# A change to a kernel

A Trainium2 kernel in Tile for eight cores. Each change is traced through the code before it is run; then its result is given, and at the end why.

## The inputs

From the reference program:

~~~python
kernel_name = 'mk_conv_seq_d1_conv_nchw256_124839'
_drawn_inputs = setup_float32
def setup_float32(seed: int = 0):
    np.random.seed(seed)
    _w = jnp.asarray
    def _rec_inputs():
        import jax
        import jax.numpy as jnp
        _gk = jax.random.key(0)
        x = 7.22e-05 + 1 * jax.random.normal(jax.random.fold_in(_gk, 1), (32, 256, 32, 32), jnp.float32)
        return x
    x = _rec_inputs()
    def _L0_conv_setup():
        import jax, jax.numpy as jnp
        import numpy as np
        EPS = 1e-05
        GROUPS = 8
        def group_norm(x, w, b):
            B, C, H, W = x.shape
            xg = x.reshape(B, GROUPS, C // GROUPS, H, W)
            mu = xg.mean(axis=(2, 3, 4), keepdims=True)
            var = xg.var(axis=(2, 3, 4), keepdims=True)
            xn = ((xg - mu) * jax.lax.rsqrt(var + EPS)).reshape(B, C, H, W)
            return xn * w[None, :, None, None] + b[None, :, None, None]
        key = jax.random.key(0)
        ks = jax.random.split(key, 6)
        B, C, H, W = (32, 256, 32, 32)
        x = jax.random.normal(ks[0], (B, C, H, W), dtype=jnp.float32)
        norm_w = jnp.ones((C,), dtype=jnp.float32)
        norm_b = jnp.zeros((C,), dtype=jnp.float32)
        qkv_w = jax.random.normal(ks[1], (3 * C, C), dtype=jnp.float32) * C ** (-0.5)
        proj_w = jax.random.normal(ks[2], (C, C), dtype=jnp.float32) * C ** (-0.5)
        proj_b = jnp.zeros((C,), dtype=jnp.float32)
        return {'x': x, 'norm_w': norm_w, 'norm_b': norm_b, 'qkv_w': qkv_w, 'proj_w': proj_w, 'proj_b': proj_b}
    _L0_conv_all = _L0_conv_setup()
    _L0_conv_in = {k: v for k, v in _L0_conv_all.items() if k in ('norm_w', 'norm_b', 'qkv_w', 'proj_w', 'proj_b', )}
    del _L0_conv_all
    return {
        "x": x,
        "L0_conv_norm_w": _L0_conv_in["norm_w"],
        "L0_conv_norm_b": _L0_conv_in["norm_b"],
        "L0_conv_qkv_w": _L0_conv_in["qkv_w"],
        "L0_conv_proj_w": _L0_conv_in["proj_w"],
        "L0_conv_proj_b": _L0_conv_in["proj_b"],
    }
def setup_float32(seed=0):
    import zlib
    import numpy as np
    out = dict(_drawn_inputs(seed))
    spreads = {'L0_conv_norm_w': (1.0, 0.2), 'L0_conv_norm_b': (0.0, 0.1), 'L0_conv_proj_b': (0.0, 0.1)}
    factors = {}
    for name, (base, spread) in spreads.items():
        noise = np.random.default_rng([zlib.crc32(name.encode()), seed]).standard_normal(out[name].shape)
        drawn = base * np.exp(spread * noise) if base else spread * noise
        out[name] = jnp.asarray(drawn.astype(out[name].dtype))
    for name, factor in factors.items():
        out[name] = (out[name] * factor).astype(out[name].dtype)
    return out
def setup_inputs():
    return {k: jnp.asarray(v).astype(jnp.bfloat16) for k, v in setup_float32(0).items()}
~~~

## The kernel

This version passes the check below.

~~~python
import concourse.bass as bass
import concourse.tile as tile
from concourse import mybir
from concourse.kernels.custom_comms.operand import get_peer_info
from concourse.kernels.custom_comms.mesh import tile_mesh_allgather_device
from concourse.libnrt import ArmIdentity
BF16 = mybir.dt.bfloat16
F32 = mybir.dt.float32
I32 = mybir.dt.int32
ALU = mybir.AluOpType
ACT = mybir.ActivationFunctionType
ENG = mybir.EngineType
AX = mybir.AxisListType
NCORES = 8
C = 256
N = 1024
NIMG = 4
NH = 2
HN = N // NH
CT = 2
MT = N // 128
NS = MT // 2
EPS = 1e-5
SPLIT = (4, 5, 6, 7, 8, 9)
Z_HI = 2.0 ** 60
Z_LO = 2.0 ** -44
Z_MIN = 2.0 ** -64
Z_UNIT = 2.0 ** -20
SAFE = 72.0
def input_shard_spec():
    return {"x": (("core_a", "core_b", "hbm"), None, None, None)}
def _phys_of_logical():
    return {ArmIdentity(k, n=128).logical: ArmIdentity(k, n=128).pa for k in range(128)}
def kernel(tc, ins, outs):
    nc = tc.nc
    x, out = ins["x"], outs[0]
    xv = x.rearrange("b (t p) h w -> b p t (h w)", p=128)
    xd = x.rearrange("b (t p) h w -> b t p (h w)", p=128)
    ov = out.rearrange("b (t p) h w -> b p t (h w)", p=128)
    orv = out.rearrange("(r i) (t p) h w -> i t p r (h w)", p=128, i=NIMG)
    phys = _phys_of_logical()
    blocks = [(i, h, 0, HN) for i in range(NIMG - 1) for h in range(NH)]
    blocks += [(NIMG - 1, h, q0, HN // 2) for h in range(NH) for q0 in (0, HN // 2)]
    NB = len(blocks)
    chunks = [(b, 0, CT) for b in range(NB) if b not in SPLIT]
    chunks += [(b, c2, 1) for b in SPLIT for c2 in range(CT)]
    chunks.sort()
    chunk_of = {(b, c0 + cn - 1): k for k, (b, c0, cn) in enumerate(chunks)}
    with (
        tc.sbuf_pool(name="const", bufs=1) as const,
        tc.sbuf_pool(name="xs", bufs=NIMG) as xs,
        tc.sbuf_pool(name="work", bufs=2) as work,
        tc.sbuf_pool(name="small", bufs=2) as small,
        tc.psum_pool(name="ps_s", bufs=2) as ps_s,
        tc.psum_pool(name="ps_o", bufs=2) as ps_o,
        tc.psum_pool(name="ps_g", bufs=2) as ps_g,
    ):
        recv = const.tile([128, NCORES - 1, NIMG, NH, CT, HN], BF16, name="recv")
        every = const.tile([128, NCORES, 1], F32, name="every")
        bad = const.tile([128, 1], F32, name="bad")
        with (
            tc.collective(
                replica_groups=[list(range(NCORES))], shared_outs=[recv[:], every[:]],
                sems=len(chunks) + 2
            ) as cc,
            tc.manual_schedule(engines={ENG.PE, ENG.DVE, ENG.Activation, ENG.SP, ENG.Pool}),
        ):
            xt = [xs.tile([128, NH, CT, HN], BF16, name="xt") for _ in range(NIMG)]
            wqkv = const.tile([128, 6, C], BF16, name="wqkv")
            wqkv_v = ins["L0_conv_qkv_w"].rearrange("(t p) c -> p t c", p=128)
            wp = const.tile([128, CT, C], BF16, name="wp")
            vecs = const.tile([128, 3, CT], BF16, name="vecs")
            def load_x(eng, i, h):
                eng.dma_start(out=xt[i][:, h], in_=xv[i][:, :, h * HN:(h + 1) * HN])
            nc.scalar.preload_act_table_set("natural_log_exp_and_others")
            for h in range(NH):
                for ct in range(CT):
                    nc.sync.dma_start(out=xt[0][:, h, ct], in_=xv[0][:, ct, h * HN:(h + 1) * HN])
            nc.sync.dma_start(out=wqkv[:, 0:4, :], in_=wqkv_v[:, 0:4, :])
            for k, nm in enumerate(("L0_conv_norm_w", "L0_conv_norm_b", "L0_conv_proj_b")):
                nc.sync.dma_start(
                    out=vecs[:, k, :], in_=ins[nm].rearrange("(t p) -> p t", p=128))
            nc.sync.dma_start(
                out=wp[:], in_=ins["L0_conv_proj_w"].rearrange("(t p) c -> p t c", p=128))
            nc.sync.dma_start(out=wqkv[:, 4:6, :], in_=wqkv_v[:, 4:6, :])
            for i in range(1, NIMG):
                for h in range(NH):
                    load_x(nc.sync, i, h)
            ones = const.tile([128, 512], BF16, name="ones")
            nc.vector.memset(ones[:], 1.0)
            ident = const.tile([128, 128], BF16, name="ident")
            nc.gpsimd.memset(ident[:], 0.0)
            nc.gpsimd.affine_select(
                out=ident[:], in_=ident[:], compare_op=ALU.not_equal, fill=1.0, base=0,
                pattern=[[-1, 128]], channel_multiplier=1)
            gmat = const.tile([128, 128], F32, name="gmat")
            nc.vector.memset(gmat[:], 0.0)
            for g in range(4):
                nc.vector.memset(gmat[32 * g:32 * g + 32, 32 * g:32 * g + 32], 1.0 / 64.0)
            gmatb = const.tile([128, 128], BF16, name="gmatb")
            nc.vector.tensor_copy(gmatb[:], gmat[:])
            mhalf = const.tile([128, CT], F32, name="mhalf")
            nc.vector.memset(mhalf[:], -0.5)
            zlim = const.tile([128, 2], F32, name="zlim")
            nc.gpsimd.memset(zlim[:, 0:1], -Z_HI * Z_UNIT)
            nc.gpsimd.memset(zlim[:, 1:2], Z_LO * Z_UNIT)
            zmin = const.tile([128, 1], F32, name="zmin")
            nc.gpsimd.memset(zmin[:], Z_MIN)
            eps = const.tile([128, 1], F32, name="eps")
            nc.gpsimd.memset(eps[:], EPS)
            vecf = const.tile([128, 3, CT], F32, name="vecf")
            def warm(k):
                ps = ps_s.tile([128, 2, HN], F32, name="s")
                for _ in range(k):
                    nc.tensor.matmul(ps[:, 0, :], ones[:, :128], ones[:], start=True, stop=True)
            hs, gs, vs, norms = {}, {}, {}, {}
            def norm_stats(i, h, cts=range(CT)):
                if i not in norms:
                    norms[i] = {"st": small.tile([128, NH, CT, 6], F32, name="st"),
                                "mv": small.tile([128, NH, CT, 2], F32, name="mv")}
                for ct in cts:
                    nc.vector.bn_stats(norms[i]["st"][:, h, ct, :], xt[i][:, h, ct, :])
            def norm_stats_act(i, h, ct):
                mv = norms[i]["mv"]
                junk = small.tile([128, HN], BF16, name="junk")
                nc.scalar.activation(junk[:], xt[i][:, h, ct, :], ACT.Square, scale=HN ** -0.5,
                                     accum_out=mv[:, h, ct, 1:2])
                nc.scalar.activation(junk[:], xt[i][:, h, ct, :], ACT.Identity, scale=1.0 / HN,
                                     accum_out=mv[:, h, ct, 0:1])
            def norm_aggr(h, ct):
                nc.vector.bn_aggr(norms[0]["mv"][:, h, ct], norms[0]["st"][:, h, ct])
            def norm_second(h, ct):
                mv = norms[0]["mv"][:, h, ct]
                nc.vector.scalar_tensor_tensor(mv[:, 1:2], mv[:, 0:1], mv[:, 0:1], mv[:, 1:2],
                                               ALU.mult, ALU.add)
            def norm_pre(i, eng, split=False):
                st = norms[i]["st"][:].rearrange("p h t s -> p (h t) s")
                mv = norms[i]["mv"][:].rearrange("p h t s -> p (h t) s")
                for k in range(NH * CT):
                    nc.vector.bn_aggr(mv[:, k, :], st[:, k])
                sq = small.tile([128, NH * CT], F32, name="sq")
                eng.tensor_tensor(sq[:], mv[:, :, 0], mv[:, :, 0], ALU.mult)
                eng.tensor_tensor(mv[:, :, 1], mv[:, :, 1], sq[:], ALU.add)
                mv = norms[i]["mv"]
                eng.tensor_tensor(mv[:, 0], mv[:, 0], mv[:, 1], ALU.add)
                if split:
                    s3 = small.tile([128, 3, CT, 2], BF16, name="s3")
                    eng.tensor_copy(s3[:, 0], mv[:, 0])
                    for k in range(2):
                        eng.tensor_tensor(mv[:, k + 1 & 1], mv[:, k], s3[:, k], ALU.subtract)
                        eng.tensor_copy(s3[:, k + 1], mv[:, k + 1 & 1])
                    norms[i]["s3"] = s3
            def norm_mm(i, halves=1, spare=False):
                if "s3" in norms[i]:
                    ps = (ps_o.tile([128, 3, CT, 2], F32, name="po") if spare else
                          ps_g.tile([128, 3, CT, 2], F32, name="ps"))
                    nc.tensor.matmul(ps[:].rearrange("p k t s -> p (k t s)"), gmatb[:],
                                     norms[i]["s3"][:].rearrange("p k t s -> p (k t s)"),
                                     start=True, stop=True)
                    norms[i]["ps"] = ps
                    return
                ps = ps_g.tile([128, CT, 2], F32, name="ps")
                for h in range(halves):
                    nc.tensor.matmul(ps[:].rearrange("p t s -> p (t s)"), gmat[:],
                                     norms[i]["mv"][:, h].rearrange("p t s -> p (t s)"),
                                     start=h == 0, stop=h == halves - 1)
                norms[i]["ps"] = ps
            def norm_post(i, eng):
                gm = small.tile([128, CT, 2], F32, name="gm")
                if "s3" in norms[i]:
                    gm3 = small.tile([128, 3, CT, 2], F32, name="gm3")
                    nc.scalar.copy(gm3[:], norms[i]["ps"][:])
                    eng.tensor_tensor(gm[:], gm3[:, 1], gm3[:, 2], ALU.add)
                    eng.tensor_tensor(gm[:], gm[:], gm3[:, 0], ALU.add)
                else:
                    nc.scalar.copy(gm[:], norms[i]["ps"][:])
                var = small.tile([128, CT], F32, name="var")
                eng.tensor_tensor(var[:], gm[:, :, 0], gm[:, :, 0], ALU.mult)
                eng.tensor_tensor(var[:], gm[:, :, 1], var[:], ALU.subtract)
                eng.tensor_scalar(var[:], var[:], 0.0, EPS, ALU.max, ALU.add)
                rstd = small.tile([128, CT], F32, name="rstd")
                nc.gpsimd.tensor_tensor(rstd[:], var[:], mhalf[:], ALU.pow)
                ab = small.tile([128, 2, CT], F32, name="ab")
                eng.tensor_tensor(ab[:, 0], rstd[:], vecf[:, 0], ALU.mult)
                eng.tensor_tensor(ab[:, 1], gm[:, :, 0], ab[:, 0], ALU.mult)
                eng.tensor_tensor(ab[:, 1], vecf[:, 1], ab[:, 1], ALU.subtract)
                norms[i]["ab"] = ab
                hs[i] = work.tile([128, CT, N], BF16, name="h_sb")
            def norm_post_first():
                gp = norms[0]["ps"]
                var = small.tile([128, CT], F32, name="var")
                sq = small.tile([128, CT], F32, name="sqm")
                nc.scalar.activation(sq[:], gp[:, :, 0], ACT.Square)
                nc.vector.tensor_tensor(var[:], gp[:, :, 1], sq[:], ALU.subtract)
                nc.vector.tensor_scalar(var[:], var[:], 0.0, None, ALU.max)
                lnv = small.tile([128, CT], F32, name="lnv")
                nc.scalar.activation(lnv[:], var[:], ACT.Ln, bias=eps[:])
                rstd = small.tile([128, CT], F32, name="rstd")
                nc.scalar.activation(rstd[:], lnv[:], ACT.Exp, scale=-0.5)
                mw = small.tile([128, CT], F32, name="mw")
                nc.vector.scalar_tensor_tensor(mw[:], gp[:, :, 0], -1.0, vecf[:, 0], ALU.mult,
                                               ALU.mult)
                nc.vector.tensor_copy(msb[:].rearrange("p t c -> p (t c)"), mps[:])
                ab = small.tile([128, 2, CT], F32, name="ab")
                nc.vector.tensor_tensor(ab[:, 0], rstd[:], vecf[:, 0], ALU.mult)
                for ct in range(CT):
                    nc.vector.scalar_tensor_tensor(
                        ab[:, 1, ct:ct + 1], mw[:, ct:ct + 1], rstd[:, ct:ct + 1],
                        vecf[:, 1, ct:ct + 1], ALU.mult, ALU.add)
                norms[0]["ab"] = ab
                hs[0] = work.tile([128, CT, N], BF16, name="h_sb")
            def norm_apply(i, ct, halves, on_act=False):
                ab = norms[i]["ab"]
                h0, h1 = halves
                o = hs[i][:, ct, h0 * HN:h1 * HN].rearrange("p (h n) -> p h n", h=h1 - h0)
                if on_act:
                    nc.scalar.activation(o, xt[i][:, h0:h1, ct, :], ACT.Identity,
                                         scale=ab[:, 0, ct:ct + 1], bias=ab[:, 1, ct:ct + 1])
                else:
                    nc.vector.tensor_scalar(o, xt[i][:, h0:h1, ct, :], ab[:, 0, ct:ct + 1],
                                            ab[:, 1, ct:ct + 1], ALU.mult, ALU.add)
            def gproj(i, k, evac, spare=False):
                if k == 0:
                    gs[i] = work.tile([128, CT, N], BF16, name="g_sb")
                h, c2 = divmod(k, CT)
                ps = (ps_o.tile([128, 512], F32, name="po") if spare else
                      ps_g.tile([128, 512], F32, name="ps"))
                for ct in range(CT):
                    nc.tensor.matmul(ps[:], msb[:, ct, c2 * 128:(c2 + 1) * 128],
                                     hs[i][:, ct, h * HN:(h + 1) * HN],
                                     start=ct == 0, stop=ct == 1)
                evac(gs[i][:, c2, h * HN:(h + 1) * HN], ps[:])
            def vproj(i, k, evac):
                if k == 0:
                    vs[i] = work.tile([128, MT, C], BF16, name="v_sb")
                ps = ps_g.tile([128, 512], F32, name="ps")
                for q in range(2):
                    mt = 2 * k + q
                    for ct in range(CT):
                        nc.tensor.matmul(ps[:, q * C:(q + 1) * C],
                                         hs[i][:, ct, mt * 128:(mt + 1) * 128],
                                         wvp[:, ct, :], start=ct == 0, stop=ct == 1)
                evac(vs[i][:, 2 * k:2 * k + 2, :].rearrange("p m c -> p (m c)"), ps[:])
            pts, pss, rzs, pzs, pos = {}, {}, {}, {}, {}
            def cols(b):
                i, h, q0, w = blocks[b]
                return i, h, slice(q0, q0 + w), w, 1024 // w
            def wide(dt, k, w, size, name):
                t = work.tile([128, size], dt, name=name)
                return t[:, :k * w].rearrange("p (k w) -> p k w", w=w)
            def scores(b, j, split=1):
                i, h, qs, w, kt = cols(b)
                if j == 0:
                    pts[b] = wide(BF16, MT, w, MT * HN, "pt")
                pt = pts[b]
                ps = ps_s.tile([128, kt, w], F32, name="s")
                for k in range(kt):
                    mt = kt * j + k
                    for ct in range(CT):
                        nc.tensor.matmul(ps[:, k, :], hs[i][:, ct, mt * 128:(mt + 1) * 128],
                                         gs[i][:, ct, h * HN + qs.start:h * HN + qs.stop],
                                         start=ct == 0, stop=ct == 1)
                n = kt // split
                for k in range(0, kt, n):
                    nc.scalar.activation(pt[:, kt * j + k:kt * j + k + n, :], ps[:, k:k + n],
                                         ACT.Exp, scale=C ** -0.5, bias=shift[:])
            def tree(b, kt, name="s1"):
                while kt > 1:
                    kt //= 2
                    w = cols(b)[3]
                    s1 = wide(BF16, kt, w, HN, name)
                    nc.vector.tensor_tensor(s1[:], pss[b][:, 0:kt], pss[b][:, kt:2 * kt], ALU.add)
                    pss[b] = s1
            def keysum(b, j):
                w, kt = cols(b)[3:]
                pt = pts[b]
                if kt == NS:
                    first = pss.get(b)
                    pss[b] = pt[:, kt * j:kt * (j + 1)]
                    tree(b, kt, "s0" if j == 0 else "s1")
                    if j == 1:
                        both = wide(BF16, 1, w, w, "s2")
                        nc.vector.tensor_tensor(both, first[:], pss[b][:], ALU.add)
                        pss[b] = both
                    return
                if j == 1:
                    pss[b] = wide(BF16, kt, w, N, "sm")
                    nc.vector.tensor_tensor(pss[b][:], pt[:, 0:kt], pt[:, kt:2 * kt], ALU.add)
                elif j > 1:
                    nc.vector.tensor_tensor(pss[b][:], pss[b][:], pt[:, kt * j:kt * (j + 1)],
                                            ALU.add)
                if kt * (j + 1) == MT:
                    tree(b, kt)
            zbad = const.tile([128, NB, 2], F32, name="zbad")
            def zcheck(b):
                pz = pzs[b]
                for k in range(2):
                    junk = small.tile([128, HN], BF16, name="zjunk")
                    nc.scalar.activation(junk[:, :pz.shape[-1]], pz[:], ACT.Relu,
                                         scale=(1.0 - 2.0 * k) * Z_UNIT, bias=zlim[:, k:k + 1],
                                         accum_out=zbad[:, b, k:k + 1])
            def zsum(b, more=(), check=True):
                w = cols(b)[3]
                pz = ps_g.tile([128, w], F32, name="ps")
                parts = [*more, pss[b][:, 0]]
                for k, part in enumerate(parts):
                    nc.tensor.matmul(pz[:], ones[:, :128], part, start=k == 0,
                                     stop=k == len(parts) - 1)
                lz = wide(F32, 1, w, HN, "lz")[:, 0]
                nc.scalar.activation(lz, pz[:], ACT.Ln, bias=zmin[:])
                rz = wide(F32, 1, w, HN, "rz")[:, 0]
                nc.scalar.activation(rz, lz, ACT.Exp, scale=-1.0)
                rzs[b] = rz
                pzs[b] = pz
                if check:
                    zcheck(b)
            def pv(b, c2, m0, m1):
                i, h, qs, w, kt = cols(b)
                if m0 == 0:
                    pos[b, c2] = ps_o.tile([128, w], F32, name="po")
                for mt in range(m0, m1):
                    nc.tensor.matmul(pos[b, c2][:], vs[i][:, mt, c2 * 128:(c2 + 1) * 128],
                                     pts[b][:, mt, :], start=mt == 0, stop=mt == MT - 1)
            ts = {}
            def scaled(b, c2):
                w = cols(b)[3]
                last = b >= NB - 2
                t = wide(BF16 if last else F32, 1, w, w if last else HN, "tb" if last else "t")[:, 0]
                nc.vector.tensor_tensor(t, pos[b, c2][:], rzs[b], ALU.mult)
                ts[b, c2] = t
            def residual(b, c2):
                i, h, qs, w, kt = cols(b)
                t = ts[b, c2]
                o = xt[i][:, h, c2, qs]
                if b < NB - 2:
                    nc.vector.scalar_tensor_tensor(o, t, vecf[:, 2, c2:c2 + 1], o, ALU.add, ALU.add)
                else:
                    nc.vector.tensor_tensor(o, t, xpb[:, c2, qs], ALU.add)
                k = chunk_of.get((b, c2))
                if (b, c2) == (NB - 2, 0):
                    send(k, pulls=())
                elif (b, c2) == (NB - 2, 1):
                    send(k, pulls=(chunk_of[b, 0], k), before=lambda: own_store(b, 1, nc.sync))
                elif k is not None:
                    send(k)
            def finish(b, c2):
                scaled(b, c2)
                residual(b, c2)
            def own_store(b, c2, eng=nc.scalar):
                i, h, qs, w, kt = cols(b)
                eng.dma_start(out=ov[i][:, c2, h * HN + qs.start:h * HN + qs.stop],
                                    in_=xt[i][:, h, c2, qs])
            sent = cc.sems[len(chunks) + 1]
            def sends_done():
                for arm in tc.SwitchCoreId([ENG.Pool], n=128):
                    rank = arm.logical % NCORES
                    if rank != 0:
                        p = get_peer_info(arm.pa, phys[arm.logical - rank])
                        cc.wait_inc(sent, len(chunks) * bin(p.peer_dma_mask).count("1"),
                                    acquire_for_writing=[t[:] for t in xt], block_collective=True)
            def send(k, pulls=None, before=None):
                pulls = (k,) if pulls is None else pulls
                b, c0, cn = chunks[k]
                i, h, qs, w, kt = cols(b)
                cs = slice(c0, c0 + cn)
                for arm in tc.SwitchCoreId([ENG.Pool] + [ENG.SP] * (len(pulls) > 0), n=128):
                    rank = arm.logical % NCORES
                    dst = phys[arm.logical - rank]
                    if rank != 0:
                        p = get_peer_info(arm.pa, dst)
                        cc.remote_dma(
                            recv[:, rank - 1, i, h, cs, qs], xt[i][:, h, cs, qs], remote_sem=cc.sems[k],
                            local_sem=sent, pid=p.peer_pid, routing_id=p.peer_routing_id,
                            dma_engine_mask=p.peer_dma_mask)
                    elif pulls:
                        inc = sum(
                            bin(get_peer_info(phys[arm.logical + r], dst).peer_dma_mask).count("1")
                            for r in range(1, NCORES))
                        if k == 0:
                            cc.wait_entry_barrier(synchronizes=[])
                        if before:
                            before()
                        for l in pulls:
                            pull(l, inc)
            def pull(k, inc):
                b, c0, cn = chunks[k]
                i, h, qs, w, kt = cols(b)
                cs = slice(c0, c0 + cn)
                ohs = slice(h * HN + qs.start, h * HN + qs.stop)
                if b < NB - 2:
                    nc.sync.dma_start(out=ov[i][:, cs, ohs], in_=xt[i][:, h, cs, qs])
                cc.wait_inc(cc.sems[k], inc, acquire=[recv[:, :, i, h, cs, qs]])
                for c2 in range(c0, c0 + cn):
                    nc.sync.dma_start(out=orv[i, c2][:, 1:, ohs], in_=recv[:, :, i, h, c2, qs])
            act_evac = nc.scalar.copy
            dve_evac = nc.vector.tensor_copy
            warm(9)
            norm_stats(0, 0)
            norm_stats_act(0, 1, 0)
            norm_aggr(0, 0)
            norm_aggr(0, 1)
            sq = small.tile([128, CT], F32, name="sq")
            mv = norms[0]["mv"][:, 0]
            nc.gpsimd.tensor_tensor(sq[:], mv[:, :, 0], mv[:, :, 0], ALU.mult)
            nc.gpsimd.tensor_tensor(mv[:, :, 1], mv[:, :, 1], sq[:], ALU.add)
            norm_stats(0, 1, (1,))
            norm_aggr(1, 1)
            norm_second(1, 1)
            norm_mm(0, NH)
            msb = const.tile([128, CT, C], BF16, name="msb")
            mps = ps_o.tile([128, 512], F32, name="po")
            for ct in range(CT):
                for ot in range(CT):
                    nc.tensor.matmul(mps[:, ct * C:(ct + 1) * C],
                                     wqkv[:, ot, ct * 128:(ct + 1) * 128],
                                     wqkv[:, 2 + ot, :], start=ot == 0, stop=ot == 1)
            nc.vector.tensor_copy(vecf[:], vecs[:])
            norm_post_first()
            power = const.tile([128, CT], BF16, name="power")
            sqs = const.tile([128, 2, CT], F32, name="sqs")
            nc.gpsimd.tensor_tensor(sqs[:], vecf[:, 0:2], vecf[:, 0:2], ALU.mult)
            nc.gpsimd.tensor_tensor(power[:], sqs[:, 0], sqs[:, 1], ALU.add)
            wpt = const.tile([128, CT, C], BF16, name="wpt")
            pt_ = ps_g.tile([128, 1024], BF16, name="ps")
            for ot in range(CT):
                for c2 in range(CT):
                    nc.tensor.transpose(pt_[:, (2 * ot + c2) * 128:(2 * ot + c2 + 1) * 128],
                                        wp[:, c2, ot * 128:(ot + 1) * 128], ident[:])
            nc.scalar.copy(wpt[:].rearrange("p t c -> p (t c)"), pt_[:, :512])
            warm(5)
            norm_apply(0, 0, (0, 1))
            norm_apply(0, 1, (0, 1))
            norm_apply(0, 0, (1, 2), on_act=True)
            norm_apply(0, 1, (1, 2))
            m2 = const.tile([128, CT, C], BF16, name="m2")
            nc.scalar.activation(m2[:].rearrange("p t c -> p (t c)"), mps[:], ACT.Square)
            for k in range(2):
                gproj(0, k, act_evac if k % 2 else dve_evac)
            spread = ps_s.tile([128, 2, HN], F32, name="s")
            for c2 in range(CT):
                for ct in range(CT):
                    nc.tensor.matmul(spread[:, 0, c2:c2 + 1], m2[:, ct, c2 * 128:(c2 + 1) * 128],
                                     power[:, ct:ct + 1], start=ct == 0, stop=ct == 1)
            wvp = const.tile([128, CT, C], BF16, name="wvp")
            ps = ps_o.tile([128, 512], F32, name="po")
            for ct in range(CT):
                for ot in range(CT):
                    nc.tensor.matmul(ps[:, ct * C:(ct + 1) * C],
                                     wqkv[:, 4 + ot, ct * 128:(ct + 1) * 128],
                                     wpt[:, ot, :], start=ot == 0, stop=ot == 1)
            nc.scalar.copy(wvp[:].rearrange("p t c -> p (t c)"), ps[:])
            part = const.tile([128, CT], BF16, name="part")
            nc.vector.tensor_tensor(part[:], spread[:, 0, 0:CT], power[:], ALU.mult)
            gproj(0, 2, dve_evac)
            for c2 in range(CT):
                nc.tensor.matmul(spread[:, 1, 0:1], ones[:, :128], part[:, c2:c2 + 1],
                                 start=c2 == 0, stop=c2 == 1)
            shift = const.tile([128, 1], F32, name="shift")
            lns = const.tile([128, 1], F32, name="lns")
            nc.scalar.activation(lns[:], spread[:, 1, 0:1], ACT.Ln, bias=eps[:])
            nc.scalar.activation(shift[:], lns[:], ACT.Exp, scale=0.5)
            nc.gpsimd.tensor_scalar(shift[:], shift[:], -1.0, SAFE, ALU.mult, ALU.add)
            nc.gpsimd.tensor_scalar(shift[:], shift[:], 0.0, None, ALU.min)
            gproj(0, 3, act_evac, spare=True)
            xpb = const.tile([128, CT, HN], BF16, name="xpb")
            for b in range(NB - 1):
                i, h, qs, w, kt = cols(b)
                ns = MT // kt
                nxt = i + 1
                first = h == 0 and qs.start == 0
                for j in range(ns):
                    scores(b, j)
                    if first and nxt < NIMG and b > 0 and j == 0:
                        norm_mm(nxt)
                        norm_post(nxt, nc.gpsimd)
                    s0, s1 = 4 * j // ns, 4 * (j + 1) // ns
                    for s in range(s0, s1):
                        if first:
                            vproj(i, s, act_evac)
                        elif nxt < NIMG:
                            for k in ((), (0,), (1,), (2, 3))[s] if b == 1 else (s,):
                                gproj(nxt, k, act_evac)
                        if b > 0:
                            c2, q = divmod(s, 2)
                            late = blocks[b - 1][3] < HN
                            if s == 1 and not late:
                                zsum(b - 1)
                            pv(b - 1, c2, q * 4, (q + 1) * 4)
                            if s == 1 and late:
                                zsum(b - 1)
                            if s == 1:
                                finish(b - 1, 0)
                    if first and nxt < NIMG:
                        if b == 0 and j < NH:
                            norm_stats(nxt, j)
                        if b == 0 and j == 1:
                            norm_pre(nxt, nc.vector, split=True)
                        if b == 0 and j == 2:
                            norm_mm(nxt, spare=True)
                            norm_post(nxt, nc.gpsimd)
                        if b > 0 and j >= 2:
                            norm_apply(nxt, j - 2, (0, NH))
                    elif not first and nxt + 1 < NIMG:
                        if j < NH:
                            norm_stats(nxt + 1, j)
                        if j == NH - 1:
                            norm_pre(nxt + 1, nc.gpsimd, split=True)
                    if b == NB - 2 and j == ns - 1:
                        scaled(b - 1, 1)
                    keysum(b, j)
                if b == 0:
                    for ct in range(CT):
                        norm_apply(nxt, ct, (0, NH))
                if b == NB - 2:
                    residual(b - 1, 1)
                elif b > 0:
                    finish(b - 1, 1)
                if b == 2:
                    for c2 in range(CT):
                        nc.gpsimd.tensor_scalar(xpb[:, c2], xt[NIMG - 1][:, NH - 1, c2],
                                                vecf[:, 2, c2:c2 + 1], None, ALU.add)
            a, b = NB - 2, NB - 1
            half = MT // 2
            scores(b, 0)
            pv(a, 0, 0, MT - 1)
            zsum(a, check=False)
            pv(a, 0, MT - 1, MT)
            keysum(b, 0)
            finish(a, 0)
            scores(b, 1, split=2)
            own_store(a, 0)
            pv(a, 1, 0, MT)
            late = wide(BF16, 2, HN // 2, N, "sm")
            nc.vector.tensor_tensor(late[:, 0], pts[b][:, half], pts[b][:, half + 1], ALU.add)
            nc.vector.tensor_tensor(late[:, 1], late[:, 0], pss[b][:, 0], ALU.add)
            pss[b] = late[:, 1:]
            finish(a, 1)
            pv(b, 0, 0, 2)
            zsum(b, [pts[b][:, m] for m in range(half + 2, MT)], check=False)
            pv(b, 0, 2, MT)
            finish(b, 0)
            own_store(b, 0)
            zcheck(a)
            pv(b, 1, 0, MT)
            finish(b, 1)
            own_store(b, 1)
            zcheck(b)
            nc.vector.tensor_reduce(bad[:], zbad[:], AX.XY, ALU.max)
            cc.remote_dma_broadcast_einops(
                every[:], bad[:], remote_sem=cc.sems[len(chunks)], repeat="R p f -> S p R f")
            sends_done()
            cc.wait_inc(cc.sems[len(chunks)], 16, acquire=[every[:]])
            flag = const.tile([128, 2], F32, name="flag")
            nc.vector.tensor_reduce(flag[:, 0:1], every[:], AX.XY, ALU.max)
            flagi = const.tile([128, 1], I32, name="flagi")
            nc.vector.tensor_scalar(flagi[:], flag[:, 0:1], 0.0, None, ALU.is_gt)
        redo = nc.values_load(flagi[0:1, 0:1], min_val=0, max_val=1,
                              skip_runtime_bounds_check_because="the result of a comparison")
        with tc.If(redo, preferred_fallthrough_block=False):
            flat = recv[:].rearrange("p a b c d e -> p (a b c d e)")
            n = NH * CT * HN
            with tc.For_i(0, NIMG) as img:
                i = 0
                norms.clear()
                xf = xs.tile([128, CT, N], BF16, name="xt")
                xt[i] = xf[:].rearrange("p c (h n) -> p h c n", h=NH)
                for ct in range(CT):
                    nc.gpsimd.dma_start(
                        out=xf[:, ct],
                        in_=xd[bass.ds(img, 1), ct].rearrange("b p n -> p (b n)"))
                for h in range(NH):
                    norm_stats(i, h)
                norm_pre(i, nc.vector)
                norm_mm(i)
                norm_post(i, nc.vector)
                for ct in range(CT):
                    norm_apply(i, ct, (0, NH))
                for k in range(4):
                    gproj(i, k, dve_evac)
                    vproj(i, k, act_evac)
                with tc.For_i(0, N, 128) as q0:
                    qs = bass.ds(q0, 128)
                    ps = ps_s.tile([128, 2, HN], F32, name="s")
                    for k in range(2):
                        for ct in range(CT):
                            nc.tensor.matmul(ps[:, k, :], gs[i][:, ct, qs],
                                             hs[i][:, ct, k * HN:(k + 1) * HN],
                                             start=ct == 0, stop=ct == 1)
                    mx = small.tile([128, 4], F32, name="mx")
                    nc.vector.tensor_reduce(mx[:, 0:1], ps[:], AX.XY, ALU.max)
                    nc.vector.tensor_scalar(mx[:, 1:2], mx[:, 0:1], -(C ** -0.5), None, ALU.mult)
                    p_sb = work.tile([128, N], BF16, name="sm")
                    nc.scalar.activation(p_sb[:], ps[:].rearrange("p k q -> p (k q)"), ACT.Exp,
                                         scale=C ** -0.5, bias=mx[:, 1:2], accum_out=mx[:, 2:3])
                    nc.vector.reciprocal(mx[:, 3:4], mx[:, 2:3])
                    nc.vector.tensor_scalar(p_sb[:], p_sb[:], mx[:, 3:4], None, ALU.mult)
                    pt_ = ps_g.tile([128, N], BF16, name="ps")
                    for mt in range(MT):
                        nc.tensor.transpose(pt_[:, mt * 128:(mt + 1) * 128],
                                            p_sb[:, mt * 128:(mt + 1) * 128], ident[:])
                    pt = wide(BF16, MT, 128, MT * HN, "pt")
                    nc.scalar.copy(pt.rearrange("p m q -> p (m q)"), pt_[:])
                    po = ps_o.tile([128, CT, 128], F32, name="po")
                    for c2 in range(CT):
                        for mt in range(MT):
                            nc.tensor.matmul(po[:, c2], vs[i][:, mt, c2 * 128:(c2 + 1) * 128],
                                             pt[:, mt, :], start=mt == 0, stop=mt == MT - 1)
                        nc.vector.scalar_tensor_tensor(
                            xf[:, c2, qs], po[:, c2], vecf[:, 2, c2:c2 + 1], xf[:, c2, qs],
                            ALU.add, ALU.add)
                nc.gpsimd.tensor_copy(flat[:, bass.ds(img * n, n)],
                                      xf[:].rearrange("p c n -> p (c n)"))
            for i in range(NIMG):
                a = NIMG * n + (i % 3) * NCORES * n
                got = flat[:, a:a + NCORES * n].rearrange("p (r f) -> p r f", r=NCORES)
                tile_mesh_allgather_device(
                    tc, got, flat[:, i * n:(i + 1) * n], "R p f -> S p R f",
                    replica_groups=[list(range(NCORES))])
                got = got.rearrange("p r (c n) -> p r c n", c=CT)
                for c2 in range(CT):
                    nc.gpsimd.dma_start(out=orv[i, c2], in_=got[:, :, c2])
~~~

## The check

Each version is built for the chip and then run in the instruction-level simulator with its race detector on. The run must end, and the outputs must be finite and agree with the reference within bounds. A version can fail by a data race, a semaphore race, a deadlock, NaN or inf, wrong values, a read of memory that it has not written, or a refusal by the build. The simulator fills memory that was never written with NaN and refuses most reads of bytes that still belong to an earlier tile. Tile gives a tile its slot at its first write; tiles of one tag take their slots in the order in which the code first writes them, while other ready work may be reordered; a deadlock over slots is found when the kernel is built.

## Change 1, to the kernel above

~~~diff
--- before.py
+++ after.py
@@ -23,9 +23,7 @@
 EPS = 1e-5
 SPLIT = (4, 5, 6, 7, 8, 9)
 Z_HI = 2.0 ** 60
-Z_LO = 2.0 ** -44
-Z_MIN = 2.0 ** -64
-Z_UNIT = 2.0 ** -20
+Z_LO = 2.0 ** -60
 SAFE = 72.0
 def input_shard_spec():
     return {"x": (("core_a", "core_b", "hbm"), None, None, None)}
@@ -102,10 +100,8 @@
             mhalf = const.tile([128, CT], F32, name="mhalf")
             nc.vector.memset(mhalf[:], -0.5)
             zlim = const.tile([128, 2], F32, name="zlim")
-            nc.gpsimd.memset(zlim[:, 0:1], -Z_HI * Z_UNIT)
-            nc.gpsimd.memset(zlim[:, 1:2], Z_LO * Z_UNIT)
-            zmin = const.tile([128, 1], F32, name="zmin")
-            nc.gpsimd.memset(zmin[:], Z_MIN)
+            nc.gpsimd.memset(zlim[:, 0:1], -Z_HI)
+            nc.gpsimd.memset(zlim[:, 1:2], Z_LO)
             eps = const.tile([128, 1], F32, name="eps")
             nc.gpsimd.memset(eps[:], EPS)
             vecf = const.tile([128, 3, CT], F32, name="vecf")
@@ -219,14 +215,15 @@
                 else:
                     nc.vector.tensor_scalar(o, xt[i][:, h0:h1, ct, :], ab[:, 0, ct:ct + 1],
                                             ab[:, 1, ct:ct + 1], ALU.mult, ALU.add)
-            def gproj(i, k, evac, spare=False):
+            def gproj(i, k, evac, spare=False, m=None):
                 if k == 0:
                     gs[i] = work.tile([128, CT, N], BF16, name="g_sb")
+                m = msb if m is None else m
                 h, c2 = divmod(k, CT)
                 ps = (ps_o.tile([128, 512], F32, name="po") if spare else
                       ps_g.tile([128, 512], F32, name="ps"))
                 for ct in range(CT):
-                    nc.tensor.matmul(ps[:], msb[:, ct, c2 * 128:(c2 + 1) * 128],
+                    nc.tensor.matmul(ps[:], m[:, ct, c2 * 128:(c2 + 1) * 128],
                                      hs[i][:, ct, h * HN:(h + 1) * HN],
                                      start=ct == 0, stop=ct == 1)
                 evac(gs[i][:, c2, h * HN:(h + 1) * HN], ps[:])
@@ -263,7 +260,7 @@
                 n = kt // split
                 for k in range(0, kt, n):
                     nc.scalar.activation(pt[:, kt * j + k:kt * j + k + n, :], ps[:, k:k + n],
-                                         ACT.Exp, scale=C ** -0.5, bias=shift[:])
+                                         ACT.Exp, scale=tame[:, 0:1] if i == 0 else C ** -0.5)
             def tree(b, kt, name="s1"):
                 while kt > 1:
                     kt //= 2
@@ -291,13 +288,13 @@
                                             ALU.add)
                 if kt * (j + 1) == MT:
                     tree(b, kt)
-            zbad = const.tile([128, NB, 2], F32, name="zbad")
+            zbad = const.tile([128, NB + 1, 2], F32, name="zbad")
             def zcheck(b):
                 pz = pzs[b]
                 for k in range(2):
                     junk = small.tile([128, HN], BF16, name="zjunk")
                     nc.scalar.activation(junk[:, :pz.shape[-1]], pz[:], ACT.Relu,
-                                         scale=(1.0 - 2.0 * k) * Z_UNIT, bias=zlim[:, k:k + 1],
+                                         scale=1.0 - 2.0 * k, bias=zlim[:, k:k + 1],
                                          accum_out=zbad[:, b, k:k + 1])
             def zsum(b, more=(), check=True):
                 w = cols(b)[3]
@@ -307,7 +304,7 @@
                     nc.tensor.matmul(pz[:], ones[:, :128], part, start=k == 0,
                                      stop=k == len(parts) - 1)
                 lz = wide(F32, 1, w, HN, "lz")[:, 0]
-                nc.scalar.activation(lz, pz[:], ACT.Ln, bias=zmin[:])
+                nc.scalar.activation(lz, pz[:], ACT.Ln)
                 rz = wide(F32, 1, w, HN, "rz")[:, 0]
                 nc.scalar.activation(rz, lz, ACT.Exp, scale=-1.0)
                 rzs[b] = rz
@@ -455,12 +452,18 @@
             for c2 in range(CT):
                 nc.tensor.matmul(spread[:, 1, 0:1], ones[:, :128], part[:, c2:c2 + 1],
                                  start=c2 == 0, stop=c2 == 1)
-            shift = const.tile([128, 1], F32, name="shift")
-            lns = const.tile([128, 1], F32, name="lns")
-            nc.scalar.activation(lns[:], spread[:, 1, 0:1], ACT.Ln, bias=eps[:])
-            nc.scalar.activation(shift[:], lns[:], ACT.Exp, scale=0.5)
-            nc.gpsimd.tensor_scalar(shift[:], shift[:], -1.0, SAFE, ALU.mult, ALU.add)
-            nc.gpsimd.tensor_scalar(shift[:], shift[:], 0.0, None, ALU.min)
+            tame = const.tile([128, 2], F32, name="tame")
+            ratio = const.tile([128, 2], F32, name="ratio")
+            nc.scalar.activation(ratio[:, 0:1], spread[:, 1, 0:1], ACT.Ln, scale=SAFE ** -2,
+                                 bias=eps[:])
+            nc.scalar.activation(ratio[:, 1:2], ratio[:, 0:1], ACT.Exp, scale=-0.5)
+            nc.gpsimd.tensor_scalar(tame[:, 0:1], ratio[:, 1:2], 1.0, C ** -0.5, ALU.min, ALU.mult)
+            nc.gpsimd.tensor_scalar(tame[:, 1:2], ratio[:, 1:2], 1.0, None, ALU.min)
+            for k in range(2):
+                nc.gpsimd.tensor_scalar(zbad[:, NB, k:k + 1], ratio[:, 1:2], -1.0, 1.0,
+                                        ALU.mult, ALU.add)
+            mtame = const.tile([128, CT, C], BF16, name="mtame")
+            nc.gpsimd.tensor_scalar(mtame[:], msb[:], tame[:, 1:2], None, ALU.mult)
             gproj(0, 3, act_evac, spare=True)
             xpb = const.tile([128, CT, HN], BF16, name="xpb")
             for b in range(NB - 1):
@@ -478,8 +481,8 @@
                         if first:
                             vproj(i, s, act_evac)
                         elif nxt < NIMG:
-                            for k in ((), (0,), (1,), (2, 3))[s] if b == 1 else (s,):
-                                gproj(nxt, k, act_evac)
+                            for k in ((), (), (0, 1), (2, 3))[s] if b == 1 else (s,):
+                                gproj(nxt, k, act_evac, m=mtame)
                         if b > 0:
                             c2, q = divmod(s, 2)
                             late = blocks[b - 1][3] < HN
~~~

### Trace

1. The hunks, in order.
 - Constants: `Z_LO` goes from 2^-44 to 2^-60; `Z_MIN` and `Z_UNIT` go.
 - `zlim` memsets lose the factor `Z_UNIT`; const tile `zmin` goes.
 - `gproj` gains `m=None`, the stationary operand, defaulting to `msb`.
 - `scores`: the `Exp` loses `bias=shift[:]`; its scale is `tame[:, 0:1]` for image 0 and `C ** -0.5` otherwise.
 - `zbad` grows to [128, NB + 1, 2].
 - `zcheck` scale becomes +1 or -1.
 - `zsum`'s `Ln` loses its bias.
 - `shift` and `lns` are replaced by `tame`, `ratio`, two Pool writes of `zbad[:, NB]`, and `mtame` [128, 2, 256] BF16.
 - The gproj schedule at b == 1 becomes `((), (), (0, 1), (2, 3))`, with `m=mtame`.

2. Removed names. `Z_UNIT` was read in the two `zlim` memsets and in `zcheck`, all rewritten. `Z_MIN` was read only by the `zmin` memset, and `zmin` only by `zsum`'s `Ln`. Outside its own block, `shift` was read only in `scores`; the redo loop uses `bias=mx[:, 1:2]`. `lns` was local to its block. No dangling name is left.

3. Does the closure `scores` find `tame` written? Its first call is `scores(b, j)` in `for b in range(NB - 1)`, after the `tame` block. `tame[:, 0:1]` is written by `nc.gpsimd.tensor_scalar(tame[:, 0:1], ratio[:, 1:2], 1.0, C ** -0.5, ALU.min, ALU.mult)`. `ratio[:, 1:2]` comes from the ACT `Exp` on `ratio[:, 0:1]`, which comes from the `Ln` on `spread[:, 1, 0:1]`. The producing matmul with `ones` stands just above. Every byte has a writer first, and Tile supplies the cross-engine waits.

4. Values. Is the tame factor one on these inputs? Entries of `msb` are sums of 256 products of weights with variance 1/256, so their variance is about 1/256. `power` is near 1.1 on average. `spread` is about 65536/256 times 1.2, roughly 300. Divided by 72² = 5184 that is about 0.058; `eps` adds 1e-5. `Ln` gives about -2.85, and `Exp` with scale -0.5 gives about 4.2. `min(4.2, 1) * C ** -0.5` is 0.0625 exactly, and `tame[:, 1:2]` is 1. The former shift was `min(72 - 17, 0)` = 0, so dropping the bias changes nothing here.

5. Image consistency. Image 0 uses `gproj(0, k, ...)` with `msb` and the scale `tame[:, 0:1]`. Images 1 to 3 all come through `gproj(nxt, k, act_evac, m=mtame)` and use `C ** -0.5`. With factor 1, `mtame` is a bf16 copy of `msb` without rounding. In the redo loop `gproj(i, k, dve_evac)` takes `msb` and computes a maximum, so it needs no factor. No image gets the factor twice.

6. Does the added `zbad` row trip the flag? `zbad[:, NB, k]` = 1 - 4.2 = -3.2. The other columns are sums of `Relu`. `Relu(z - 2^60)` and `Relu(2^-60 - z)` are 0: logits have a spread near 1, so z is of order 1e3 to 1e4. The maximum is 0, `is_gt` 0 gives 0, and `redo` is not taken.

7. Is all of `zbad` written before `tensor_reduce(bad[:], zbad[:], ...)`? NB = 6 + 4 = 10. The loop over b = 1..8 calls `zsum(b - 1)` with the check for 0..7; `zcheck(a)` covers 8, `zcheck(b)` covers 9; Pool writes row 10, both k. The Pool and ACT writes touch disjoint SBUF columns of one tile, and the reduce depends on both. No unwritten column remains.

8. `Ln` without bias on `pz`: the default bias is already used by `nc.scalar.activation(rz, lz, ACT.Exp, scale=-1.0)`. The argument is positive and moderate, so no inf arises. `zmin` at 2^-64 did not alter such a sum in fp32.

9. Operand legality. An ACT scale by a [128,1] pointer is allowed by the Trainium skill's ScalarE page (scale and bias as immediates or pointers, PSUM input included). The Pool instructions read only SBUF: `ratio`, `msb`, `tame`; none touches PSUM. The pointer `tame[:, 1:2]` is F32 beside bf16 data, the same form as `xpb` with `vecf`. `Ln` with a float scale and the pointer `eps` is the stated affine.

10. Order on the manually scheduled Pool queue: tame, tame, zbad, zbad, mtame, then `norm_post(1, nc.gpsimd)`. The first four wait on early ACT results; `mtame` waits on `msb`, copied by DVE in `norm_post_first`. None waits on a later instruction. ACT's first `Exp` of `scores(0, 0)` waits on `tame`, with nothing on Pool ahead of `tame` needing that `Exp`. No cycle.

11. Block b = 1 by hand: w = 512, kt = 2, ns = 4, so s = j. ps_g order before it ends with `vproj(0, 2)`, `vproj(0, 3)`. Then s = 1: `pz` of block 0 takes `vproj(0, 2)`'s slot. s = 2: gproj 0 takes `vproj(0, 3)`'s slot, evacuated in block 0; gproj 1 takes `pz`'s slot, whose readers `Ln` and `zcheck` were queued on ACT at s = 1. s = 3: gproj 2 and 3 take those of gproj 0 and 1, whose copies precede on ACT. The `Exp` of scores j = 2 stands before them on ACT and needs only PE work already queued. `gs[1]` is allocated at k == 0, before k = 1. It is complete before `scores(2, 0)`. `hs[1]` is applied at the end of b = 0. This closes without a cycle.

12. `mtame` against its first read at b = 1, s = 2: Pool wrote it before block 0 in program order, and PE waits on that write through Tile. Its tag is alone in a bufs=1 pool, so no slot wait arises.

13. Space. const before, padded to 32 B: `recv` 114688, `wqkv` 3072, six 1 KiB tiles 6144, `xpb` 2048, `ident`/`gmat`/`gmatb` 1024, little tiles 576: 127552. xs: 16384. work: 2 × 32256 = 64512. small: 2 × 2560 = 5120. Total 213568. 208 KiB is 212992, which the passing version would already exceed by 576, so the real limit is above that approximate figure, or the count is a little high. The change adds 1024 + 64 and drops 96; `zbad` goes from 80 to 88 bytes, both padded to 96. Net +992, total 214560. The exact limit is not printed; a residual doubt stays open here.

14. Semaphores and sends: `sems=len(chunks) + 2`, `send`, `pull` and `sends_done` are untouched, so their counts stand.

15. Weighing. Numerically the change is an identity on these inputs: factor 1, shift formerly 0, flag 0. The riskiest new access is image 0's `Exp` reading `tame[:, 0:1]`, closed by the preceding Pool write that Tile orders. The moved gproj pair closes on the ACT order of `zcheck`. The one open item is 992 more bytes of SBUF near an approximate limit. The forecast is a pass.

Verdict before the run: it passes the check (chance of passing: 86 in 100).

### Result

The version was refused by the build.

~~~text
ValueError: Not enough space for pool "small" with 5 kb per partition, max_allocated=0 in MemoryType.SB. There was 4.3125 kb per partition left
Pool allocated at kernel.py:63
~~~

## Trying a fix

Pool "small" asks for 5 KiB per partition and finds 4.3125 left, so 704 bytes are missing. `small` is opened last, so `const`, `xs` and `work` take their space first. `mtame` adds 1024 bytes to `const`, `tame` and `ratio` add 64 padded, and dropping `zmin`, `shift` and `lns` returns 96: net 992. The passing version therefore had only 288 bytes spare. The line that sets it off is `mtame = const.tile([128, CT, C], BF16, name="mtame")`. A repair has to free at least 704 bytes. `m2` has the same shape and dtype and is read only by the first group of `spread` matmuls, which stand before the write of `mtame`. Reusing it returns 1024 bytes; trimming small tiles could not, and `msb` must stay unscaled for image 0 and the redo loop.

~~~diff
--- before.py
+++ after.py
@@ -463,5 +463,5 @@
                 nc.gpsimd.tensor_scalar(zbad[:, NB, k:k + 1], ratio[:, 1:2], -1.0, 1.0,
                                         ALU.mult, ALU.add)
-            mtame = const.tile([128, CT, C], BF16, name="mtame")
+            mtame = m2
             nc.gpsimd.tensor_scalar(mtame[:], msb[:], tame[:, 1:2], None, ALU.mult)
             gproj(0, 3, act_evac, spare=True)
~~~

Const shrinks by 1024 bytes, so `small` fits with 320 to spare. The new write-after-read on `m2` is ordered: Tile tracks the PE reads, and `tame` already follows from `spread`, which those reads produced. Nothing reads the squares later. The remaining risk is a fault that the refused allocation hid, such as the moved projections at b == 1 or the bare `Ln`; the trace of slots and values found none, so a pass is likely. Chance of passing: 90 in 100.

The patched version passed the check.

The run confirms that the pools now fit and the rest passes the check; it was not run on a chip. The patch cures the fault and gives up only the separate tile, so the squares in `m2` are overwritten. "trimming small tiles could not" is too broad: in `small`, `junk` and `zjunk` are both [128, HN] BF16 with two buffers, so one shared name would free 2048 bytes.

## Why change 1 failed

The padded pools must together fit the partition; the build's message shows that they did not, with 5 KiB asked for `small` and 4.3125 left. The Trainium skill's SBUF page gives only about 208 KiB usable, and the room implied here is 160 bytes under that. Before the change nothing but the narrow margin protected these lines: every `const` tile keeps its own bytes, so a further 1 KiB tile could not be absorbed.

On a chip. The build refuses this version, so no program exists and nothing reaches a chip.

The trace in hindsight. Step 13 reached the place and closed it wrongly. Its growth of 992 recounts correctly, but its `work` pool does not: the tiles sum to 31744 per buffer, not 32256, so its totals are 1024 too high. The right ones are 212544 before and 213536 after. Its claim that the passing version exceeds 212992 by 576 is therefore false: that version stands 448 under. The step then wrote "a residual doubt stays open here" and left it there. Step 15 reduced this to "992 more bytes of SBUF near an approximate limit" and still forecast a pass at 86.

What was assumed is that the unknown slack above the passing version covers 992 bytes. Nothing printed supported that. By the right count the page's own figure, 224 KiB less 16 KiB, leaves 448 bytes, and the change goes 544 past it, so the known evidence pointed to a refusal.

Of the step's two explanations, "the count is a little high" was the true one, by 1024 bytes in `work`; the message's 5 KB confirms only the counted 5120 for `small`. The exact limit is not printed, but refusal deserved a far greater weight. The message concerns space only, so it tests none of the other steps; the patched version passed.

To carry over. When a change adds a permanent `const` tile to a kernel whose padded pool sum stands within a kilobyte of the roughly 208 KiB of the SBUF page, recount every tag and treat a kilobyte of growth as a likely refusal, and look for a dead tile of the same shape, here `m2`.
